# A change to a kernel

A Trainium2 kernel in raw Bass. Each change is traced through the code before it is run; then its result is given, and at the end why.

## The inputs

The reference program's inputs, by name, type and shape:

~~~text
dense_ctx: float32 [512, 16]
ids: int32 [512, 32]
tbl_0: float32 [125000, 32]
tbl_1: float32 [125000, 32]
tbl_2: float32 [1250, 32]
tbl_3: float32 [125000, 32]
tbl_4: float32 [1250, 32]
tbl_5: float32 [1250, 32]
tbl_6: float32 [1000, 32]
tbl_7: float32 [1250, 32]
tbl_8: float32 [1000, 32]
tbl_9: float32 [12500, 32]
tbl_10: float32 [1250, 32]
tbl_11: float32 [125000, 32]
tbl_12: float32 [1000, 32]
tbl_13: float32 [125000, 32]
tbl_14: float32 [125000, 32]
tbl_15: float32 [125000, 32]
tbl_16: float32 [1000, 32]
tbl_17: float32 [1000, 32]
tbl_18: float32 [12500, 32]
tbl_19: float32 [1000, 32]
tbl_20: float32 [1250, 32]
tbl_21: float32 [1000, 32]
tbl_22: float32 [1000, 32]
tbl_23: float32 [1000, 32]
tbl_24: float32 [1000, 32]
tbl_25: float32 [1000, 32]
tbl_26: float32 [1250, 32]
tbl_27: float32 [12500, 32]
tbl_28: float32 [1250, 32]
tbl_29: float32 [1000, 32]
tbl_30: float32 [1000, 32]
tbl_31: float32 [1250, 32]
W_top1: float32 [272, 512]
b_top1: float32 [512]
W_top2: float32 [512, 256]
b_top2: float32 [256]
W_top3: float32 [256, 1]
L0_rec_W0: float32 [1024, 128]
L0_rec_W1: float32 [4096, 128]
~~~

## The kernel

This version passes the check below. Lines that stand in the diff are not repeated here, as marked.

~~~python
from contextlib import ExitStack
import concourse.bass as bass
from concourse import mybir
FP32 = mybir.dt.float32
INT32 = mybir.dt.int32
ALU = mybir.AluOpType
ACT = mybir.ActivationFunctionType
P = 128
B, F, D = 512, 32, 32
J = 128
CTX = 16
N1, N2 = 512, 256
T = B // P
Q = P // D
G = P // Q
HALF = F // 2
# ... lines 17 to 28 stand in the diff
SIDE = P // 2
# ... lines 30 to 35 stand in the diff
        def sbuf(name, shape, dt=FP32):
            return ctx.enter_context(nc.sbuf_tensor(name, shape, dt))
        def sem(name):
            return ctx.enter_context(nc.semaphore(name))
        idx = sbuf("idx", [P, T, F], INT32)
        rows = sbuf("rows", [P, F * D])
# ... lines 42 to 56 stand in the diff
        w0_rows = pairs[:, 0:5, :].rearrange("p g n -> p (g n)")[:, 0:F * F * J // P].rearrange(
            "p (k j) -> p k j", j=J)
# ... lines 59 to 73 stand in the diff
        top2 = sbuf("top2", [P, M1, N2])
        top3 = sbuf("top3", [P, M2])
        bias2 = sbuf("bias2", [P, M2])
        dense = sbuf("dense", [P, T, CTX])
        dense_t = sbuf("dense_t", [CTX + 1, T, P])
        inter = late[:, 0:2 * P].rearrange("p (k x) -> p k x", k=2)
        hid1 = late[:, 2 * P:(2 + M1) * P].rearrange("p (m x) -> p m x", m=M1)
        hid2 = late[:, (2 + M1) * P:(2 + M1 + M2) * P].rearrange("p (m x) -> p m x", m=M2)
        y_row = sbuf("y_row", [1, B])
        psum = ctx.enter_context(nc.psum_tensor("psum", [P, 8, BANK], FP32))
        near_bank, far_bank = ([psum[:, 2 * kind + n, :].rearrange("p (s x h) -> p h s x", s=2, h=F)
                                for n in range(2)] for kind in range(2))
        wide_bank = [psum[:, 4 + n, 0:BANK // 2].rearrange("p (x h) -> p h x", h=F) for n in range(2)]
        def by_side(columns, k):
            return columns.rearrange("p h (s x) -> p h s x", s=2)[:, :, :, k * QS:(k + 1) * QS]
        ps_x = psum[:, 6, 0:2 * P].rearrange("p (k x) -> p k x", k=2)
        ps_h1 = psum[:, 7, :].rearrange("p (m x) -> p m x", m=M1)
        ps_h2 = psum[:, 7, 0:M2 * P].rearrange("p (m x) -> p m x", m=M2)
        ps_y = psum[0:1, 7, M2 * P:(M2 + 1) * P]
        def view(flat, start, *dims):
# ... lines 94 to 109 stand in the diff
        def near_row(s, quarter, i):
            return (s - 1) * F + quarter * (F4 if s < NEXT else F4 // 2) + i
        ids_loaded = sem("ids_loaded")
        w0_loaded = sem("w0_loaded")
        w1_loaded = [sem(f"w1_loaded{n}") for n in range(4)]
        tower_loaded = sem("tower_loaded")
        ident_cleared = sem("ident_cleared")
        ident_ready = sem("ident_ready")
        blocks_cleared = sem("blocks_cleared")
        gathered = [sem(f"gathered{u}") for u in range(4)]
        rows_turned = sem("rows_turned")
        fields_ready = sem("fields_ready")
        products_ready = sem("products_ready")
        squares_ready = sem("squares_ready")
        w0_turned = sem("w0_turned")
        w0_t_saved = sem("w0_t_saved")
        w0_packed = sem("w0_packed")
        dense_loaded = sem("dense_loaded")
        ones_set = sem("ones_set")
        dense_turned = sem("dense_turned")
        dense_saved = sem("dense_saved")
        w_rest_ready = sem("w_rest_ready")
        w0_wrapped = sem("w0_wrapped")
        w_near_ready = sem("w_near_ready")
        near_cleared = sem("near_cleared")
# ... lines 135 to 140 stand in the diff
        v_formed = sem("v_formed")
        v_saved = sem("v_saved")
        v_turned = sem("v_turned")
        v_added = sem("v_added")
        v_square_turned = sem("v_square_turned")
        v_square_saved = sem("v_square_saved")
# ... lines 147 to 153 stand in the diff
        h1_ready = sem("h1_ready")
        h2_summed = sem("h2_summed")
        h2_ready = sem("h2_ready")
        y_summed = sem("y_summed")
        y_saved = sem("y_saved")
        y_stored = sem("y_stored")
# ... lines 160 to 166 stand in the diff
        @block.sync
        def _(sp):
            sp.dma_start(idx[:, :, :], ids.rearrange("p (t f) -> p t f", t=T)).then_inc(ids_loaded, 16)
            sp.dma_start(w0_rows, w0.rearrange("(k p) j -> p k j", p=P)).then_inc(w0_loaded, 16)
            sp.dma_start(dense[:, :, :], dense_ctx.rearrange("(t p) c -> p t c", p=P)).then_inc(dense_loaded, 16)
            w1_v = w1.rearrange("(h m) j -> m h j", m=J)
            for n in range(4):
                part = slice(n * F4, (n + 1) * F4)
                sp.dma_start(w1_sb[:, part, :], w1_v[:, part, :]).then_inc(w1_loaded[n], 16)
            for r in range(Q):
                sp.dma_start(w0_sb[r * F:(r + 1) * F, :, :], w0_v[r]).then_inc(w0_packed, 16)
            with nc.allow_non_contiguous_dma(reason="a few hundred biases"):
                for dst, src in (
                    (top1[:, :, :], w_top1[0:2 * J, :].rearrange("(k p) n -> p k n", p=P)),
                    (top1_ctx[0:CTX, :], w_top1[2 * J:2 * J + CTX, :]),
                    (top1_ctx[CTX:CTX + 1, :], b_top1.unsqueeze(0)),
                    (top2[:, :, :], w_top2.rearrange("(k p) n -> p k n", p=P)),
                    (top3[:, :], w_top3.rearrange("(k p) n -> p (k n)", p=P)),
                    (bias2[:, :], b_top2.rearrange("(k p) -> p k", p=P)),
                ):
# ... lines 187 to 198 stand in the diff
            sp.wait_ge(y_stored, 16)
        @block.gpsimd
        def _(pool):
            nc.gpsimd.memset(ident[:, :], 0.0).then_inc(ident_cleared, 1)
            pool.wait_ge(ident_cleared, 1)
            nc.gpsimd.affine_select(out=ident[:, :], in_=ident[:, :], compare_op=ALU.not_equal, fill=1.0,
                                    base=0, pattern=[[-1, P]], channel_multiplier=1).then_inc(ident_ready, 1)
            pool.wait_ge(ids_loaded, 16)
            for t in range(T):
                for f in range(F):
                    if t and f % F4 == 0:
                        pool.wait_ge(rows_turned, (t - 1) * 4 + f // F4 + 1)
                    pool.indirect_dma_start(rows[:, f * D:(f + 1) * D], None, tables[f],
                                            bass.IndirectOffsetOnAxis(idx[:, t, f:f + 1], 0)
                                            ).then_inc(gathered[f // F4], 16)
        @block.vector
# ... lines 215 to 229 stand in the diff
                    w0_wrap[:, :, :, at:at + n], view(squares[:, :], 0, quarter_step, (F, F4), (1, n)),
                    view(squares[:, :], 0, quarter_step, (1, F4), (F, n)), ALU.add)
            last.then_inc(w0_wrapped, 1)
            dve.wait_ge(w0_wrapped, 1)
            for s in range(1, NEXT + 1):
                n = F4 if s < NEXT else F4 // 2
                start = near_row(s, 0, 0)
                last = nc.vector.tensor_copy(
                    w_near[:, start:start + 4 * n].rearrange("p (u i) -> p u i", u=4),
                    view(squares[:, :], F * F + s, (F4 * WRAP, 4), (WRAP + 1, n)))
            last.then_inc(w_near_ready, 1)
            nc.vector.memset(moved_near[:, :, :], 0.0).then_inc(near_cleared, 1)
            nc.vector.memset(diag_blocks[:, :, :, :], 0.0).then_inc(blocks_cleared, 1)
            left = sums[:, 0:F * LW]
# ... lines 244 to 252 stand in the diff
                    last = nc.vector.tensor_tensor(
                        dst,
# ... lines 255 to 285 stand in the diff
                    nc.vector.transpose(fields[:, u, 0:F4, :].rearrange("p f g -> p (f g)"),
                                        rows[:, u * F4 * D:(u + 1) * F4 * D]).then_inc(rows_turned, 1)
                dve.wait_ge(rows_turned, (t + 1) * 4)
                nc.vector.tensor_copy(fields[:, :, F4:WRAP, :], fields[:, :, 0:NEXT, :]).then_inc(fields_ready, 1)
                dve.wait_ge(fields_ready, t + 1)
            def form_products(n):
                gs = slice(n * G // NP, (n + 1) * G // NP)
                for q in range(Q):
                    own = slice(q * D, (q + 1) * D)
                    nc.vector.tensor_copy(
                        diag_blocks[own, gs, q, :].rearrange("p g (u f) -> p g u f", u=4),
                        fields[own, :, 0:F4, gs].rearrange("p u f g -> p g u f"))
                by_group = fields[:, :, :, gs].rearrange("p u f g -> p g u f")
                for s in range(1, NEXT + 1):
                    n = F4 if s < NEXT else F4 // 2
                    start = near_row(s, 0, 0)
                    nc.vector.tensor_tensor(
                        pairs[:, gs, start:start + 4 * n].rearrange("p g (u i) -> p g u i", u=4),
                        by_group[:, :, :, 0:n], by_group[:, :, :, s:s + n], ALU.mult)
                for half in range(2):
                    start = NEAR + half * SQ
                    shape = [P, G // NP, F4, F4]
                    last = nc.vector.tensor_tensor(
                        pairs[:, gs, start:start + SQ].rearrange("p g (i j) -> p g i j", i=F4),
                        by_group[:, :, 2 * half, 0:F4].unsqueeze(3).to_broadcast(shape),
                        by_group[:, :, 2 * half + 1, 0:F4].unsqueeze(2).to_broadcast(shape), ALU.mult)
                last.then_inc(products_ready, 1)
            def save_quad(t, k):
                dve.wait_ge(quad_formed, t * NQ + k + 1)
                for half in range(2):
                    own = slice(half * SQ, (half + 1) * SQ)
                    last = nc.vector.tensor_copy(by_side(far[own], k),
                                                 far_bank[k % 2][own, (1 - half) * HALF:(2 - half) * HALF])
                last.then_inc(quad_saved_dve, 1)
            dve.wait_ge(blocks_cleared, 1)
            turn_rows(0)
            form_products(0)
            form_products(1)
            for k in range(NQ):
                save_quad(0, k)
                if k + 2 < NP:
                    form_products(k + 2)
                for n in near_banks(k):
                    add_moved(n)
            with dve.Fori(1, T) as t:
                turn_rows(t)
                for n in range(NP):
                    form_products(n)
                dve.wait_ge(x_summed, t)
                for k in range(NQ):
                    save_quad(t, k)
        @block.scalar
# ... lines 338 to 353 stand in the diff
                b = 2 + 2 * (k % 3)
                nc.scalar.copy(sums[:, 2 * k * LW:2 * (k + 1) * LW].rearrange("p (h w) -> p h w", h=2),
# ... lines 356 to 381 stand in the diff
                    nc.scalar.activation(hid1, ps_h1, ACT.Relu).then_inc(h1_ready, 1)
                if k == 1:
                    act.wait_ge(h2_summed, t + 1)
                    for m in range(M2):
                        last = nc.scalar.activation(hid2[:, m, :], ps_h2[:, m, :], ACT.Relu,
                                                    bias=bias2[:, m:m + 1])
                    last.then_inc(h2_ready, 1)
                if k == 2:
                    act.wait_ge(y_summed, t + 1)
                    nc.scalar.copy(y_row[:, bass.ds(t * P, P)], ps_y).then_inc(y_saved, 1)
            def save_x(t):
                act.wait_ge(x_summed, t + 1)
                nc.scalar.copy(inter[:, :, :], ps_x).then_inc(x_saved, 1)
            act.wait_ge(tower_loaded, 16 * 6)
            for k in range(NQ):
                save_quad(0, k)
            with act.Fori(1, T) as t:
                form_squares(t)
# ... lines 400 to 409 stand in the diff
        @block.tensor
        def _(pe):
            def mm(*args, **kw):
# ... lines 413 to 437 stand in the diff
                if k == 2:
# ... lines 439 to 463 stand in the diff
                    pe.wait_ge(v_added, k - 1)
# ... lines 465 to 476 stand in the diff
                    pe.wait_ge(quad_saved_act, t * NQ + k - 1)
                    pe.wait_ge(quad_saved_dve, t * NQ + k - 1)
# ... lines 479 to 513 stand in the diff
                    for m in range(M1):
                        mm(ps_h1[:, m, :], top1_ctx[:, m * P:(m + 1) * P], dense_t[:, bass.ds(t, 1), :],
                           start=m == 0, stop=False, skip_group_check=True)
                    pe.wait_ge(x_saved, t + 1)
                    for m in range(M1):
                        for i in range(2):
                            last = mm(ps_h1[:, m, :], top1[:, i, m * P:(m + 1) * P], inter[:, i, :],
                                      start=False, stop=i == 1, skip_group_check=True)
                    last.then_inc(h1_summed, 1)
                if k == 1:
                    pe.wait_ge(h1_ready, t + 1)
                    for m in range(M2):
                        for i in range(M1):
                            last = mm(ps_h2[:, m, :], top2[:, i, m * P:(m + 1) * P], hid1[:, i, :],
                                      start=i == 0, stop=i == M1 - 1)
                    last.then_inc(h2_summed, 1)
                if k == 2:
                    pe.wait_ge(h2_ready, t + 1)
                    for i in range(M2):
                        last = mm(ps_y, top3[:, i:i + 1], hid2[:, i, :], start=i == 0, stop=i == M2 - 1)
                    last.then_inc(y_summed, 1)
            pe.wait_ge(v_saved, NN + NF)
            pe.wait_ge(tower_loaded, 16 * 6)
            pe.wait_ge(moved_near_ready, 2)
            for k in range(NQ):
                form_quad(0, k, first=k < 2)
                for n in near_banks(k):
                    turn_near(n)
            contract(0, first=True)
# ... lines 543 to 552 stand in the diff
def kernel(**inputs):
    import numpy as np
    import concourse.bacc as bacc
    from concourse.bass_utils import run_bass_kernel_spmd
    nc = bacc.Bacc("TRN2", target_bir_lowering=False, num_devices=1)
    arrays = {}
    def dram(name):
        a = np.ascontiguousarray(inputs[name])
        arrays["in_" + name] = a
        return nc.dram_tensor("in_" + name, a.shape, mybir.dt.from_np(a.dtype), kind="ExternalInput").ap()
    ids = inputs["ids"].reshape(T, 2, NQ, QUAD // 2, Q, F).transpose(4, 2, 1, 3, 0, 5).reshape(P, T * F)
    inputs = {**inputs, "ids": ids}
    tables = [dram(f"tbl_{f}") for f in range(F)]
    args = {name: dram(name) for name in ("dense_ctx", "ids", "W_top1", "b_top1", "W_top2", "b_top2", "W_top3",
                                          "L0_rec_W0", "L0_rec_W1")}
    out = nc.dram_tensor("out", (B, 1), FP32, kind="ExternalOutput").ap()
    build(nc, args["dense_ctx"], args["ids"], tables, args["W_top1"], args["b_top1"], args["W_top2"],
          args["b_top2"], args["W_top3"], args["L0_rec_W0"], args["L0_rec_W1"], out)
    result = run_bass_kernel_spmd(nc, [arrays], core_ids=[0])
    return result.results[0]["out"]
~~~

## The check

Each version is built for the chip and then run in the instruction-level simulator with its race detector on. The run must end, and the outputs must be finite and agree with the reference within bounds. A version can fail by a data race, a semaphore race, a deadlock, NaN or inf, wrong values, a read of memory that it has not written, or a refusal by the build. The simulator fills memory that was never written with NaN and refuses most reads of bytes that still belong to an earlier tile.

## Change 1, to the kernel above

~~~diff
--- before.py
+++ after.py
@@ -17,12 +17,14 @@
 F4 = F // 4
 NEXT = F4 // 2
 WRAP = F4 + NEXT
-NEAR = 4 * F4 * (F4 - 1) // 2
+NEAR_PAIRS = 2 * F4 * (F4 - 1)
+NEAR = NEAR_PAIRS + HALF
 SQ = F4 * F4
 FAR = 2 * SQ
 PAIRS = NEAR + FAR
 CROSS = HALF * HALF
-LW = SQ + CROSS + F
+LW = SQ + CROSS + HALF + SQ
+WIDE = F + HALF
 BANK = 512
 QUAD = BANK // P
 NQ = G // QUAD
@@ -30,6 +32,8 @@
 QS = QUAD * Q // 2
 NP = 4
 HPB = BANK // J
+SQUARED = HALF * F // P
+PACKED = F4 + SQUARED
 M1, M2 = N1 // P, N2 // P
 def build(nc, dense_ctx, ids, tables, w_top1, b_top1, w_top2, b_top2, w_top3, w0, w1, out):
     with ExitStack() as ctx:
@@ -42,15 +46,15 @@
         fields = sbuf("fields", [P, 4, WRAP, G])
         diag_blocks = sbuf("diag_blocks", [P, G, Q, F])
         pairs = sbuf("pairs", [P, G, PAIRS])
-        squares = sbuf("squares", [P, G * 2 * F])
-        squares_v = squares[:, :].rearrange("p (g k f) -> p g k f", g=G, k=2)
+        squares = sbuf("squares", [P, G * WIDE])
+        squares_v = squares[:, :].rearrange("p (g r) -> p g r", g=G)
         sums = sbuf("sums", [P, F * LW + F4 * P])
         at = F * P
-        near = sums[0:NEAR, 0:at].rearrange("p (h x) -> p h x", h=F)
+        near = sums[:, 0:at].rearrange("p (h x) -> p h x", h=F)
         far = sums[:, at:at + HALF * P].rearrange("p (h x) -> p h x", h=HALF)
         at += HALF * P
-        packed = sums[:, at:at + 2 * F4 * P].rearrange("p (k f x) -> p k f x", k=2, f=F4)
-        at += 2 * F4 * P
+        packed = sums[:, at:at + PACKED * P].rearrange("p (f x) -> p f x", f=PACKED)
+        at += PACKED * P
         wide = sums[:, at:at + F * SIDE].rearrange("p (h x) -> p h x", h=F)
         w1_sb = sbuf("w1_sb", [P, F, J])
         w0_sb = sbuf("w0_sb", [P, F4, J])
@@ -59,15 +63,15 @@
         w0_t = squares[:, 0:F * F].rearrange("p (a c) -> p a c", a=F)
         w0_wrap = squares[:, F * F:F * F + F * WRAP].rearrange("p (u a c) -> p u a c", u=4, a=F4)
         w_near = sbuf("w_near", [P, NEAR])
-        w_rest = sbuf("w_rest", [P, FAR + CROSS + F])
+        w_rest = sbuf("w_rest", [P, LW])
         v_near = sbuf("v_near", [P, F, J])
         v_far = sbuf("v_far", [P, HALF, J])
-        v_square = sbuf("v_square", [P, F4, J])
+        v_square = sbuf("v_square", [P, SQUARED, J])
         moved_near = sbuf("moved_near", [P, F, NEAR])
         late = sbuf("late", [P, F4 * P])
         moved_far = [part.rearrange("p (h r) -> p h r", h=F4)
                      for part in (sums[:, F * LW:F * LW + F4 * P], late[:, :])]
-        moved_square = sbuf("moved_square", [P, F4, P])
+        moved_square = sbuf("moved_square", [P, SQUARED, P])
         ident = sbuf("ident", [P, P])
         top1 = sbuf("top1", [P, 2, N1])
         top1_ctx = sbuf("top1_ctx", [CTX + 1, N1])
@@ -94,16 +98,11 @@
             return bass.AP(flat.tensor, flat.offset + start, [flat.ap[0], *dims])
         def left_at(h, a, c):
             a, c = min(a, c), max(a, c)
-            second = h >= HALF
             if a < HALF <= c:
-                at = SQ + a * HALF + c - HALF
-            elif c < HALF:
-                at = a * F4 + c - F4
-            else:
-                at = SQ + CROSS + F + (a - HALF) * F4 + c - HALF - F4
-            return h * LW + at - second * SQ
-        def squares_at(h):
-            return h * LW + SQ + CROSS - (h >= HALF) * SQ
+                return h * LW + SQ + a * HALF + c - HALF
+            if c < HALF:
+                return h * LW + a * F4 + c - F4
+            return h * LW + SQ + CROSS + HALF + (a - HALF) * F4 + c - HALF - F4
         def others(quarter):
             half = quarter // 2
             return ((4 * half + 1 - quarter) * F4, F4), ((1 - half) * HALF, HALF)
@@ -135,6 +134,7 @@
         left_formed = sem("left_formed")
         left_saved = sem("left_saved")
         moved_far_ready = sem("moved_far_ready")
+        own_far_added = sem("own_far_added")
         moved_near_ready = sem("moved_near_ready")
         squares_copied = sem("squares_copied")
         moved_square_ready = sem("moved_square_ready")
@@ -147,7 +147,7 @@
         quad_formed = sem("quad_formed")
         quad_saved_act = sem("quad_saved_act")
         quad_saved_dve = sem("quad_saved_dve")
-        wide_packed = [sem("squares_packed"), sem("fields_packed")]
+        wide_packed = [sem("fields_packed"), sem("squares_packed")]
         x_summed = sem("x_summed")
         x_saved = sem("x_saved")
         h1_summed = sem("h1_summed")
@@ -159,11 +159,15 @@
         y_stored = sem("y_stored")
         block = ctx.enter_context(nc.Block())
         NF, NN = HALF // HPB, F // HPB
-        NEAR_BANKS, FAR_BANKS = (0, 1, 4, 5), (6, 7, 2, 3)
-        PACKS = 16 * 2 * Q
+        NEAR_BANKS, FAR_BANKS, SQUARE_BANK = (0, 1, 4, 5), (4, 5, 7, 0), 1
+        PACKING = (0, F, F4, 0), (F, HALF, SQUARED, F4)
+        PACKS = 16 * 2 * P // F, 16 * 2 * P // HALF
         w0_v = w0.rearrange("(r f c) j -> r c f j", r=Q, f=F4)
+        EARLY = NN // 2
         def near_banks(k):
-            return {0: (), NQ - 2: (NN - 3, NN - 2)}.get(k, (min(k, NN) - 1,) if k < NQ - 1 else (NN - 1,))
+            return (k - 3,) if 0 <= k - 3 < EARLY else ()
+        def turned_bank(k):
+            return 6 + k % 2 if k < EARLY else k - EARLY
         @block.sync
         def _(sp):
             sp.dma_start(idx[:, :, :], ids.rearrange("p (t f) -> p t f", t=T)).then_inc(ids_loaded, 16)
@@ -187,12 +191,12 @@
                     sp.dma_start(dst, src).then_inc(tower_loaded, 16)
             with sp.Fori(0, T) as t:
                 sp.wait_ge(quad_saved_act, t * NQ + NQ)
-                for kind in range(2):
-                    for r in range(Q):
+                for kind, (first, n, width, at) in enumerate(PACKING):
+                    for r in range(P // n):
                         for side in range(2):
-                            start = side * 2 * F + kind * F
-                            sp.dma_start(packed[r * F:(r + 1) * F, kind, :, side * SIDE:(side + 1) * SIDE],
-                                         wide[start:start + F, r * F4:(r + 1) * F4, :]
+                            start = side * SIDE + first
+                            sp.dma_start(packed[r * n:(r + 1) * n, at:at + width, side * SIDE:(side + 1) * SIDE],
+                                         wide[start:start + n, r * width:(r + 1) * width, :]
                                          ).then_inc(wide_packed[kind], 16)
             sp.wait_ge(y_saved, T)
             sp.dma_start(out.rearrange("b o -> o b"), y_row[:, :]).then_inc(y_stored, 16)
@@ -214,16 +218,19 @@
         @block.vector
         def _(dve):
             nc.vector.memset(dense_t[:, :, :], 1.0).then_inc(ones_set, 1)
-            dve.wait_ge(w0_t_saved, 1)
+            dve.wait_ge(w0_turned, 2)
+            nc.vector.tensor_copy(squares[:, BANK:2 * BANK], psum[:, 1, :]).then_inc(w0_t_saved, 1)
+            dve.wait_ge(w0_t_saved, 2)
             swapped = w0_t.rearrange("p a c -> p c a")
             for at, first, second in ((0, (0, F4), (F4, HALF)), (SQ, (0, HALF), (HALF, F)),
-                                      (SQ + CROSS + F, (HALF, HALF + F4), (HALF + F4, F))):
+                                      (LW - SQ, (HALF, HALF + F4), (HALF + F4, F))):
                 a, c = slice(*first), slice(*second)
                 n = (a.stop - a.start) * (c.stop - c.start)
                 nc.vector.tensor_tensor(w_rest[:, at:at + n].rearrange("p (a c) -> p a c", a=a.stop - a.start),
                                         w0_t[:, a, c], swapped[:, a, c], ALU.add)
-            nc.vector.tensor_copy(w_rest[:, SQ + CROSS:SQ + CROSS + F], squares[:, 0:F * F:F + 1]
-                                  ).then_inc(w_rest_ready, 1)
+            nc.vector.tensor_copy(w_rest[:, SQ + CROSS:SQ + CROSS + HALF],
+                                  squares[:, HALF * (F + 1):F * F:F + 1]).then_inc(w_rest_ready, 1)
+            nc.vector.tensor_copy(w_near[:, NEAR_PAIRS:NEAR], squares[:, 0:HALF * F:F + 1])
             quarter_step = (F4 * (F + 1), 4)
             for at, n in ((0, F4), (F4, NEXT)):
                 last = nc.vector.tensor_tensor(
@@ -244,9 +251,7 @@
             def left_view(h, a, c, steps):
                 here = left_at(h, a, c)
                 return view(left, here, *((left_at(h + x, a + y, c + z) - here, n) for (x, y, z), n in steps))
-            dve.wait_ge(near_cleared, 1)
-            for half in range(2):
-                dve.wait_ge(left_saved, (half + 1) * F // 4)
+            def form_moved_far(half):
                 i, j, c = half * HALF, half * HALF + F4, (1 - half) * HALF
                 for n in range(2):
                     dst = moved_far[n][:, :, half * SQ:(half + 1) * SQ].rearrange("p h (i j) -> p h i j", i=F4)
@@ -255,31 +260,63 @@
                         left_view(i, j, c + n * F4, (((0, 0, 1), F4), ((1, 0, 0), F4), ((0, 1, 0), F4))),
                         left_view(j, i, c + n * F4, (((0, 0, 1), F4), ((0, 1, 0), F4), ((1, 0, 0), F4))), ALU.add)
                 last.then_inc(moved_far_ready, 1)
-                for quarter in (2 * half, 2 * half + 1):
-                    for s in range(1, NEXT + 1):
-                        runs = ((0, s, F4 - s), (F4 - s, 0, s)) if s < NEXT else ((0, s, s),)
-                        for i, j, n in runs:
-                            row = near_row(s, quarter, i)
-                            i, j = i + quarter * F4, j + quarter * F4
-                            for c, nc_ in others(quarter):
-                                last = nc.vector.tensor_tensor(
-                                    moved_near[:, c:c + nc_, row:row + n],
-                                    left_view(i, j, c, (((0, 0, 1), nc_), ((1, 1, 0), n) if n > 1 else ((0, 0, 0), 1))),
-                                    left_view(j, i, c, (((0, 0, 1), nc_), ((1, 1, 0), n) if n > 1 else ((0, 0, 0), 1))),
-                                    ALU.add)
-                last.then_inc(moved_near_ready, 1)
+            def add_own_far():
+                for half in range(2):
+                    i, h = half * HALF, (1 - half) * HALF
+                    for n in range(2):
+                        cols = moved_far[n][:, :, half * SQ:(half + 1) * SQ]
+                        last = nc.vector.tensor_tensor(
+                            cols, cols, left_view(h + n * F4, i, i + F4, (((1, 0, 0), F4), ((0, 0, 1), SQ))), ALU.add)
+                return last
+            def form_moved_near(quarter):
+                for s in range(1, NEXT + 1):
+                    runs = ((0, s, F4 - s), (F4 - s, 0, s)) if s < NEXT else ((0, s, s),)
+                    for i, j, n in runs:
+                        row = near_row(s, quarter, i)
+                        i, j = i + quarter * F4, j + quarter * F4
+                        for c, nc_ in others(quarter):
+                            last = nc.vector.tensor_tensor(
+                                moved_near[:, c:c + nc_, row:row + n],
+                                left_view(i, j, c, (((0, 0, 1), nc_), ((1, 1, 0), n) if n > 1 else ((0, 0, 0), 1))),
+                                left_view(j, i, c, (((0, 0, 1), nc_), ((1, 1, 0), n) if n > 1 else ((0, 0, 0), 1))),
+                                ALU.add)
+                return last
+            def form_moved_near_squares():
+                for quarter in range(2):
+                    row, i = NEAR_PAIRS + quarter * F4, quarter * F4
+                    for c, n in others(quarter):
+                        last = nc.vector.tensor_copy(moved_near[:, c:c + n, row:row + F4],
+                                                     left_view(i, i, c, (((0, 0, 1), n), ((1, 1, 0), F4))))
+                return last
+            dve.wait_ge(near_cleared, 1)
+            dve.wait_ge(left_saved, F // 4)
+            form_moved_far(0)
+            for quarter in range(2):
+                form_moved_near(quarter)
+            last = form_moved_near_squares()
+            last.then_inc(moved_near_ready, 1)
+            dve.wait_ge(left_saved, F // 2 * 3 // 4)
+            form_moved_near(2)
+            dve.wait_ge(left_saved, F // 2)
+            form_moved_far(1)
+            dve.wait_ge(moved_far_ready, 2)
+            add_own_far().then_inc(own_far_added, 1)
             dve.wait_ge(squares_copied, 1)
-            for r in range(Q):
-                for i, n in others(r):
-                    cols = moved_square[:, :, r * F + i:r * F + i + n]
+            for quarter in (2, 3):
+                for h, n in others(quarter):
+                    cols = moved_square[:, :, h // SQUARED * HALF:(h + n) // SQUARED * HALF].rearrange(
+                        "p f (r i) -> p r f i", i=HALF)[:, :, :, (quarter - 2) * F4:(quarter - 1) * F4]
+                    i = quarter * F4
                     last = nc.vector.tensor_tensor(
-                        cols, cols, left_view(i, i, r * F4, (((0, 0, 1), F4), ((1, 1, 0), n))), ALU.add)
+                        cols, cols, left_view(i, i, h, (((0, 0, SQUARED), n // SQUARED), ((0, 0, 1), SQUARED),
+                                                        ((1, 1, 0), F4))), ALU.add)
             last.then_inc(moved_square_ready, 1)
+            form_moved_near(3).then_inc(moved_near_ready, 1)
             def add_moved(k):
                 dve.wait_ge(v_saved, k + 1)
                 dve.wait_ge(v_turned, k + 1)
-                v = v_near[0:NEAR, k * HPB:(k + 1) * HPB, :].rearrange("p h j -> p (h j)")
-                nc.vector.tensor_tensor(v, v, psum[0:NEAR, 6 + k % 2, :], ALU.add).then_inc(v_added, 1)
+                v = v_near[:, k * HPB:(k + 1) * HPB, :].rearrange("p h j -> p (h j)")
+                nc.vector.tensor_tensor(v, v, psum[:, turned_bank(k), :], ALU.add).then_inc(v_added, 1)
             def turn_rows(t):
                 for u in range(4):
                     dve.wait_ge(gathered[u], (t + 1) * (16 * F4))
@@ -327,6 +364,8 @@
                     form_products(k + 2)
                 for n in near_banks(k):
                     add_moved(n)
+            for n in range(EARLY, NN):
+                add_moved(n)
             with dve.Fori(1, T) as t:
                 turn_rows(t)
                 for n in range(NP):
@@ -338,16 +377,17 @@
         def _(act):
             def form_squares(t):
                 act.wait_ge(fields_ready, t + 1)
-                source = fields[:, :, 0:F4, :].rearrange("p u f g -> p g u f")
-                for kind, fn in ((0, ACT.Square), (1, ACT.Copy)):
-                    nc.scalar.activation(squares_v[:, :, kind, :].rearrange("p g (u f) -> p g u f", u=4),
-                                         source, fn).then_inc(squares_ready, 1)
+                for dst, quarters, fn in ((pairs[:, :, NEAR_PAIRS:NEAR], slice(0, 2), ACT.Square),
+                                          (squares_v[:, :, F:WIDE], slice(2, 4), ACT.Square),
+                                          (squares_v[:, :, 0:F], slice(0, 4), ACT.Copy)):
+                    nc.scalar.activation(dst.rearrange("p g (u f) -> p g u f", f=F4),
+                                         fields[:, quarters, 0:F4, :].rearrange("p u f g -> p g u f"), fn
+                                         ).then_inc(squares_ready, 1)
             act.wait_ge(w0_turned, 1)
-            nc.scalar.copy(squares[:, 0:F * F], psum[:, 0:2, :].rearrange("p b n -> p (b n)")
-                           ).then_inc(w0_t_saved, 1)
+            nc.scalar.copy(squares[:, 0:BANK], psum[:, 0, :]).then_inc(w0_t_saved, 1)
             act.wait_ge(dense_turned, 1)
             act.wait_ge(ones_set, 1)
-            nc.scalar.copy(dense_t[0:CTX, :, :].rearrange("p t x -> p (t x)"), psum[0:CTX, 2, :]
+            nc.scalar.copy(dense_t[0:CTX, :, :].rearrange("p t x -> p (t x)"), psum[0:CTX, 7, :]
                            ).then_inc(dense_saved, 1)
             for k in range(F // 2):
                 act.wait_ge(left_formed, k + 1)
@@ -356,26 +396,21 @@
                                psum[:, b:b + 2, 0:LW]).then_inc(left_saved, 1)
             act.wait_ge(w_near_ready, 1)
             act.wait_ge(left_saved, F // 2)
-            for r in range(Q):
-                last = nc.scalar.copy(moved_square[:, :, r * F:(r + 1) * F],
-                                      view(sums[:, :], squares_at(r * F4), (LW, F4), (1, F)))
+            last = nc.scalar.copy(moved_square[:, :, :].rearrange("p f (r i) -> p r f i", i=HALF),
+                                  view(sums[:, :], SQ + CROSS, (SQUARED * LW, F // SQUARED), (LW, SQUARED),
+                                       (1, HALF)))
             last.then_inc(squares_copied, 1)
-            for k in range(NN + NF):
-                if k == NN:
-                    form_squares(0)
+            for k in range(NN):
                 act.wait_ge(v_formed, k + 1)
-                if k < NN:
-                    v, bank = v_near[0:NEAR, k * HPB:(k + 1) * HPB, :], NEAR_BANKS[k % 4]
-                else:
-                    v, bank = v_far[:, (k - NN) * HPB:(k - NN + 1) * HPB, :], FAR_BANKS[k - NN]
-                nc.scalar.copy(v.rearrange("p h j -> p (h j)"), psum[0:v.shape[0], bank, :]).then_inc(v_saved, 1)
-            act.wait_ge(v_square_turned, 1)
-            nc.scalar.copy(v_square[:, :, :].rearrange("p h j -> p (h j)"),
-                           psum[:, 6:8, :].rearrange("p b n -> p (b n)")).then_inc(v_square_saved, 1)
+                nc.scalar.copy(v_near[:, k * HPB:(k + 1) * HPB, :].rearrange("p h j -> p (h j)"),
+                               psum[:, NEAR_BANKS[k % 4], :]).then_inc(v_saved, 1)
             def save_quad(t, k):
                 act.wait_ge(quad_formed, t * NQ + k + 1)
-                nc.scalar.copy(by_side(near, k), near_bank[k % 2][0:NEAR])
-                nc.scalar.copy(wide[:, :, k * QS:(k + 1) * QS], wide_bank[k % 2]).then_inc(quad_saved_act, 1)
+                nc.scalar.copy(by_side(near, k), near_bank[k % 2])
+                for side in range(2):
+                    own = slice(side * SIDE, side * SIDE + WIDE)
+                    last = nc.scalar.copy(wide[own, :, k * QS:(k + 1) * QS], wide_bank[k % 2][own])
+                last.then_inc(quad_saved_act, 1)
             def tower_step(k, t):
                 if k == 0:
                     act.wait_ge(h1_summed, t + 1)
@@ -392,18 +427,32 @@
             def save_x(t):
                 act.wait_ge(x_summed, t + 1)
                 nc.scalar.copy(inter[:, :, :], ps_x).then_inc(x_saved, 1)
-            act.wait_ge(tower_loaded, 16 * 6)
+            form_squares(0)
+            act.wait_ge(moved_near_ready, 2)
             for k in range(NQ):
                 save_quad(0, k)
-            with act.Fori(1, T) as t:
-                form_squares(t)
-                save_x(t - 1)
+            for k in range(NF):
+                act.wait_ge(v_formed, NN + k + 1)
+                nc.scalar.copy(v_far[:, k * HPB:(k + 1) * HPB, :].rearrange("p h j -> p (h j)"),
+                               psum[:, FAR_BANKS[k], :]).then_inc(v_saved, 1)
+            act.wait_ge(v_square_turned, 1)
+            nc.scalar.copy(v_square[:, :, :].rearrange("p h j -> p (h j)"), psum[:, SQUARE_BANK, :]
+                           ).then_inc(v_square_saved, 1)
+            form_squares(1)
+            save_x(0)
+            act.wait_ge(tower_loaded, 16 * 6)
+            with act.Fori(1, T - 1) as t:
                 for k in range(NQ):
                     save_quad(t, k)
-                    if k == 5:
-                        tower_step(0, t - 1)
+                tower_step(0, t - 1)
+                form_squares(t + 1)
                 tower_step(1, t - 1)
                 tower_step(2, t - 1)
+                save_x(t)
+            for k in range(NQ):
+                save_quad(T - 1, k)
+            for k in range(3):
+                tower_step(k, T - 2)
             save_x(T - 1)
             for k in range(3):
                 tower_step(k, T - 1)
@@ -413,25 +462,26 @@
                 return nc.tensor.matmul(*args, **kw)
             pe.wait_ge(ident_ready, 1)
             pe.wait_ge(w0_loaded, 16)
-            for k in range(F * F // P):
-                last = nc.tensor.transpose(psum[:, k // QUAD, k % QUAD * P:(k % QUAD + 1) * P],
-                                           w0_rows[:, k, :], ident[:, :])
-            last.then_inc(w0_turned, 1)
+            for n in range(2):
+                for k in range(QUAD):
+                    last = nc.tensor.transpose(psum[:, n, k * P:(k + 1) * P], w0_rows[:, n * QUAD + k, :],
+                                               ident[:, :])
+                last.then_inc(w0_turned, 1)
             pe.wait_ge(dense_loaded, 16)
             for t in range(T):
-                last = nc.tensor.transpose(psum[0:CTX, 2, t * P:(t + 1) * P], dense[:, t, :], ident[:, :])
+                last = nc.tensor.transpose(psum[0:CTX, 7, t * P:(t + 1) * P], dense[:, t, :], ident[:, :])
             last.then_inc(dense_turned, 1)
             pe.wait_ge(w_rest_ready, 1)
-            pe.wait_ge(dense_saved, 1)
             for k in range(F // 2):
                 if 2 * k % F4 == 0:
                     pe.wait_ge(w1_loaded[2 * k // F4], 16)
                 if k >= 3:
                     pe.wait_ge(left_saved, k - 2)
-                start = 0 if 2 * k < HALF else SQ
+                if k == 2:
+                    pe.wait_ge(dense_saved, 1)
                 for n in range(2):
                     last = mm(psum[:, 2 + 2 * (k % 3) + n, 0:LW], w1_sb[:, 2 * k + n, :],
-                              w_rest[:, start:start + LW], start=True, stop=True)
+                              w_rest[:, :], start=True, stop=True)
                 last.then_inc(left_formed, 1)
             pe.wait_ge(w_near_ready, 1)
             for k in range(NN):
@@ -439,38 +489,33 @@
                     pe.wait_ge(left_saved, F // 2 - 2)
                 if k >= 4:
                     pe.wait_ge(v_saved, k - 3)
-                mm(psum[0:NEAR, NEAR_BANKS[k % 4], :], w_near[:, :], w1_sb[:, k * HPB:(k + 1) * HPB, :],
+                mm(psum[:, NEAR_BANKS[k % 4], :], w_near[:, :], w1_sb[:, k * HPB:(k + 1) * HPB, :],
                    start=True, stop=True).then_inc(v_formed, 1)
             pe.wait_ge(left_saved, F // 2)
-            pe.wait_ge(moved_far_ready, 2)
-            for k in range(NF):
-                for half in range(2):
-                    at, h = half * (SQ + CROSS + F), (1 - half) * HALF + k * HPB
-                    mm(psum[half * SQ:(half + 1) * SQ, FAR_BANKS[k], :], w_rest[:, at:at + SQ],
-                       w1_sb[:, h:h + HPB, :], start=True, stop=True)
+            def turn_near(k):
+                if 2 <= k < EARLY:
+                    pe.wait_ge(v_added, k - 1)
+                for n in range(HPB):
+                    last = nc.tensor.transpose(psum[:, turned_bank(k), n * J:(n + 1) * J],
+                                               moved_near[:, k * HPB + n, :], ident[:, :])
+                last.then_inc(v_turned, 1)
+            def turn_far(k):
+                if k == 0:
+                    pe.wait_ge(own_far_added, 1)
                 for n in range(HPB):
                     h = k * HPB + n
-                    last = mm(psum[:, FAR_BANKS[k], n * J:(n + 1) * J], moved_far[h // F4][:, h % F4, :],
-                              ident[:, :], start=False, stop=True, skip_group_check=True)
+                    last = nc.tensor.transpose(psum[:, FAR_BANKS[k], n * J:(n + 1) * J],
+                                               moved_far[h // F4][:, h % F4, :], ident[:, :])
                 last.then_inc(v_formed, 1)
-            pe.wait_ge(v_saved, NN + 2)
-            pe.wait_ge(moved_square_ready, 1)
-            for f in range(F4):
-                last = nc.tensor.transpose(psum[:, 6 + f // HPB, f % HPB * J:(f % HPB + 1) * J],
-                                           moved_square[:, f, :], ident[:, :])
-            last.then_inc(v_square_turned, 1)
-            def turn_near(k):
-                if k >= 2:
-                    pe.wait_ge(v_added, k - 1)
-                else:
-                    pe.wait_ge(v_square_saved, 1)
-                for n in range(HPB):
-                    last = nc.tensor.transpose(psum[0:NEAR, 6 + k % 2, n * J:(n + 1) * J],
-                                               moved_near[:, k * HPB + n, :], ident[:, :])
-                last.then_inc(v_turned, 1)
+            def turn_squares():
+                pe.wait_ge(moved_square_ready, 1)
+                for f in range(SQUARED):
+                    last = nc.tensor.transpose(psum[:, SQUARE_BANK, f * J:(f + 1) * J], moved_square[:, f, :],
+                                               ident[:, :])
+                last.then_inc(v_square_turned, 1)
             def form_quad(t, k, first=False):
                 if k == 0:
-                    pe.wait_ge(squares_ready, 2 * (t + 1))
+                    pe.wait_ge(squares_ready, 3 * (t + 1))
                 if k % (NQ // NP) == 0:
                     pe.wait_ge(products_ready, NP * t + 1 + k // (NQ // NP))
                 if not first:
@@ -479,35 +524,52 @@
                 blocks = diag_blocks[:, k * QUAD:(k + 1) * QUAD, :, :].rearrange("p g q h -> p g (q h)")
                 for n in range(QUAD):
                     g, columns = k * QUAD + n, slice(n * P, (n + 1) * P)
-                    mm(psum[0:NEAR, k % 2, columns], pairs[:, g, 0:NEAR], blocks[:, n, :], start=True, stop=True)
+                    mm(psum[:, k % 2, columns], pairs[:, g, 0:NEAR], blocks[:, n, :], start=True, stop=True)
                     mm(psum[:, 2 + k % 2, columns], pairs[:, g, NEAR:PAIRS], blocks[:, n, :],
                        start=True, stop=True)
                 for n in range(QUAD // 2):
                     for side in range(2):
                         g = side * QUAD // 2 + n
-                        at = (k * QUAD + g) * 2 * F
-                        last = mm(psum[side * 2 * F:(side + 1) * 2 * F, 4 + k % 2, n * P:(n + 1) * P],
-                                  squares[:, at:at + 2 * F], blocks[:, g, :], start=True, stop=True)
+                        last = mm(psum[side * SIDE:side * SIDE + WIDE, 4 + k % 2, n * P:(n + 1) * P],
+                                  squares_v[:, k * QUAD + g, :], blocks[:, g, :], start=True, stop=True)
                 last.then_inc(quad_formed, 1)
-            def contract(t, behind=None, first=False):
+            def contract(t, behind=(), first=False):
+                behind = dict(enumerate(behind))
+                if 0 in behind:
+                    behind[0]()
                 pe.wait_ge(quad_saved_act, (t + 1) * NQ)
                 pe.wait_ge(quad_saved_dve, (t + 1) * NQ)
                 if first:
                     pe.wait_ge(w0_packed, 16 * Q)
+                    for k in range(EARLY, NN):
+                        turn_near(k)
                 for h in range(F):
                     if first and h % HPB == 0:
-                        pe.wait_ge(v_added, h // HPB + 1)
-                    mm(ps_x[:, 1, :], v_near[0:NEAR, h, :], near[:, h, :], start=h == 0, stop=False)
-                if behind is not None:
-                    behind()
+                        k = h // HPB
+                        pe.wait_ge(v_added, k + 1)
+                        if k >= EARLY:
+                            turn_far(k - EARLY)
+                        if k == NN - 1:
+                            turn_squares()
+                    mm(ps_x[:, 1, :], v_near[:, h, :], near[:, h, :], start=h == 0, stop=False)
+                if 1 in behind:
+                    behind[1]()
                 for h in range(HALF):
+                    if first and h % HPB == 0:
+                        pe.wait_ge(v_saved, NN + h // HPB + 1)
                     mm(ps_x[:, 1, :], v_far[:, h, :], far[:, h, :], start=False, stop=False)
-                pe.wait_ge(wide_packed[0], (t + 1) * PACKS)
+                if 2 in behind:
+                    behind[2]()
+                pe.wait_ge(wide_packed[0], (t + 1) * PACKS[0])
                 for f in range(F4):
-                    mm(ps_x[:, 1, :], v_square[:, f, :], packed[:, 0, f, :], start=False, stop=f == F4 - 1)
-                pe.wait_ge(wide_packed[1], (t + 1) * PACKS)
-                for f in range(F4):
-                    last = mm(ps_x[:, 0, :], w0_sb[:, f, :], packed[:, 1, f, :], start=f == 0, stop=f == F4 - 1)
+                    mm(ps_x[:, 0, :], w0_sb[:, f, :], packed[:, f, :], start=False, stop=f == F4 - 1,
+                       skip_group_check=True)
+                if first:
+                    pe.wait_ge(v_square_saved, 1)
+                pe.wait_ge(wide_packed[1], (t + 1) * PACKS[1])
+                for f in range(SQUARED):
+                    last = mm(ps_x[:, 1, :], v_square[:, f, :], packed[:, F4 + f, :], start=False,
+                              stop=f == SQUARED - 1)
                 last.then_inc(x_summed, 1)
             def tower_step(k, t):
                 if k == 0:
@@ -532,7 +594,7 @@
                     for i in range(M2):
                         last = mm(ps_y, top3[:, i:i + 1], hid2[:, i, :], start=i == 0, stop=i == M2 - 1)
                     last.then_inc(y_summed, 1)
-            pe.wait_ge(v_saved, NN + NF)
+            pe.wait_ge(v_saved, NN)
             pe.wait_ge(tower_loaded, 16 * 6)
             pe.wait_ge(moved_near_ready, 2)
             for k in range(NQ):
@@ -543,10 +605,7 @@
             with pe.Fori(1, T) as t:
                 for k in range(NQ):
                     form_quad(t, k)
-                    if k == 4:
-                        tower_step(0, t - 1)
-                tower_step(1, t - 1)
-                contract(t, lambda: tower_step(2, t - 1))
+                contract(t, [lambda k=k: tower_step(k, t - 1) for k in range(3)])
             pe.wait_ge(y_saved, T - 1)
             for k in range(3):
                 tower_step(k, T - 1)
~~~

### Trace

1. Hunks in order.
- Constants: NEAR = 112 + 16 = 128, PAIRS = 256, LW = 64 + 256 + 16 + 64 = 400, WIDE = 48, SQUARED = 4, PACKED = 12.
- Buffers: `pairs`, `squares`, `sums`, `w_rest`, `v_square`, `moved_near` and `moved_square` are resized, and near, packed and wide are re-sliced.
- `left_at` is rewritten and `squares_at` goes. `own_far_added` is added.
- FAR_BANKS become (4,5,7,0), SQUARE_BANK is 1, turned banks are 6,7,6,7,0,1,2,3, and PACKS are (128, 256).
- SP packs 8 field DMAs and 16 square DMAs per t.
- DVE: w0 bank 1 copy, diagonals, moved terms in a new order, `add_own_far`, later `add_moved`.
- ACT: three `form_squares` writes, 48-partition wide saves, new loop order.
- PE: dense goes to bank 7, `w_rest` is used whole, far terms come by transpose, and `contract` is interleaved with the tower.

2. Space is close, so it is added in bytes per partition. idx 512, rows 4096, fields 6144, diag_blocks 16384, pairs 32768, squares 6144 and sums 13824*4 = 55296 give 121344. w1_sb 16384, w0_sb 4096, w_near 512, w_rest 1600, v_near 16384, v_far 8192 and v_square 2048 bring 170560. moved_near 16384, late 4096, moved_square 2048, ident 512, top1 4096, top1_ctx 2048 and top2 4096 bring 203840. top3, bias2, dense, dense_t and y_row add 4368: 208208. The Trainium skill's SBUF page leaves about 208 KiB. It fits, with about 4600 to spare for small padding.

3. Are the aliases large enough? `w0_t` plus `w0_wrap` need 1408 of 1536 elements of `squares`. `w0_rows` needs 1024 of 5*256. In `sums`, near ends at 4096, far at 6144, packed at 7680, wide at 9728. `moved_far[0]` starts at 12800, clear of them.

4. w0 start-up. ACT copies bank 0 at `w0_turned` 1 while PE fills bank 1, a different bank. DVE copies bank 1 at 2. Both increment `w0_t_saved`, but the only wait is 2, which needs both increments. The low diagonal `0:512:33` gives 16 elements, last 495. The high one `528:1024:33` gives 16, last 1023. Both match their widths.

5. Dense in bank 7: left k = 2 writes banks 6,7, and `if k == 2: pe.wait_ge(dense_saved, 1)` precedes it. ACT makes that copy before waiting on `left_formed`, so no cycle forms. The left width is 400 of 512 columns.

6. Do DVE reads of `sums` wait for the right h? `left_saved` 8 covers h 0..15, used by moved far half 0, quarters 0,1 and their squares. 12 covers h 0..23, used by quarter 2. 16 covers the rest. `left_at(16,16,24)` = 16*400 + 336, the last region of `w_rest`. Squares of quarter 1 at c=0: `left_at(8,8,0)` has offset 0, c step 8, (1,1) step LW+1; both follow the layout.

7. `add_own_far` replaces the matmuls removed for own far rows. Half 0, n=1 reads h = 24..31, pairs 0..63. Half 1, n=0 reads h = 0..7, offset 336. Destination column n*8+x is the v_far column of that h. The read-after-write on `moved_far` has `dve.wait_ge(moved_far_ready, 2)`, and PE waits `own_far_added`.

8. Square layout: ACT puts h = r*4+f, i at `[f, r*16+i]`, its source steps being (1600,8), (400,4), (1,16). DVE for quarter 2, h=24 takes r 6,7 and i 0..7 with r step 4; quarter 3, h=16 takes r 4,5 with r step 32. SP puts `wide[start:start+16, r*4:r*4+4]` on rows r*16, the same order. The f/h pairing agrees. Low squares live in `pairs` 112..127, and near rows end at 96+16 = 112, so they are disjoint from DVE's products.

9. Is `left` overwritten early? ACT writes near from offset 0 only after `moved_near_ready` 2. That increment is on `form_moved_near(3)`, the last DVE reader. DVE's far writes follow its wait for `quad_formed`, which PE increments only after its own wait for `moved_near_ready` 2, and they come after ACT's square copy was awaited.

10. V near matmuls: k=2 uses bank 4, last filled by left k=13; the printed wait is 14 saves. Good.

11. Prologue progress. PE turns n=0..3 after quads 3..6. DVE adds them after saves 3..6. turn 2 needs `v_added` 1 (DVE step 3), turn 3 needs 2 (step 4). form_products(2),(3) come at DVE steps 0,1, before quads 4 and 6 need them. No cycle.

12. Suspicion: the h=0 matmul writes bank 6 after only `v_added` 1, while turned 2 sits in bank 6. But `contract` waited `quad_saved_dve` 8, and save 7 is after `add_moved(2)` and `(3)` on DVE's queue. The Trainium skill calls that queue strict FIFO, so the reads are over.

13. Turned 4..7 fill banks 0..3 after all quads were saved. turn_far 0,1 use banks 4,5, saved likewise. turn_far 2 in bank 7 follows `v_added` 7. turn_far 3 in bank 0 and the squares in bank 1 follow `v_added` 8. ACT evacuates these, and PE waits `v_saved` 9..12 and `v_square_saved` before quads of t=1 reuse the banks.

14. Accumulation in bank 6: `ps_x[:, 0]` no longer has a start. h=0 with `start=True` clears the whole bank's bits on all quadrants, as the skill's PSUM page says, and nothing writes columns 0..127 until f=0. So f=0 overwrites and f=1..7 add. Columns 128..255 keep adding. `skip_group_check` is on the unstarted group. How the check treats its `stop` beside the open group is not printed; this stays a small risk.

15. Loop t=1. ACT did `form_squares(1)` and save_x(0) before it. PE forms quads, then tower_step(0,0), whose first write to bank 7 needs earlier readers gone. At t=2 the previous ps_y copy is before ACT's save_quad(2,..), which `form_quad` awaits. `x_saved` is awaited before h=0 overwrites bank 6.

16. ACT blocks in `form_squares(t+1)` on `fields_ready` t+2. DVE reaches turn_rows(t+1) after save_quad(t,7), without needing the tower. PE's tower_step(1) needs only `h1_ready`, issued before that. At the end t=3 ACT saves quads, runs the towers for 2, save_x(3), then the towers for 3; PE's order matches.

17. Overwrites across t: `form_squares(t+1)` follows save_quad(t,7), so PE has finished reading `pairs` and `squares`. near and wide for t+1 follow save_x(t), hence all packing waits. DMA totals 128 and 256 per t are full counts, and the next t's DMAs await new saves.

18. Operands: outputs at partitions 0 and 64 with 48 rows start on quadrants. Partitions 48..63 of `wide` are never written; SP reads 0..47 and 64..111 only. That closes the uninitialised read.

19. Weighing: no fault found. The riskiest access is the h=0 write into bank 6 beside DVE's late adds, closed by `pe.wait_ge(quad_saved_dve, (t + 1) * NQ)`. Remaining doubt lies with the group check and narrow space. The forecast is a pass.

Verdict before the run: it passes the check (chance of passing: 82 in 100).

### Result

The version passed the check.

## Why change 1 passed

A near version failed with a data race:

~~~text
PsumBankConflict: PSUM bank conflict (core 0): Activation READ(psum) and the earlier DVE READ(psum) both use PSUM bank 1, partitions 0-31, and nothing orders them: the earlier instruction is DVE instruction #3 and engine Activation is only synchronized with DVE instructions through #0.
Prior Instruction I-518 : DVE TensorTensor out=[dt.float32@w_rest_set+64:[[400, 128], [1, 256]]] in=[dt.float32@squares_set+16:[[1536, 128], [32, 16], [1, 16]], dt.float32@psum_set+512:[[4096, 128], [1, 16], [32, 16]]] op=AluOpType.add 
[cut]
~~~

From that version to this one (the hunks that bear on the fault; 9 others are left out):

~~~diff
--- before.py
+++ after.py
@@ -216,13 +219,10 @@
         def _(dve):
             nc.vector.memset(dense_t[:, :, :], 1.0).then_inc(ones_set, 1)
-            dve.wait_ge(w0_t_saved, 1)
             dve.wait_ge(w0_turned, 2)
-            w0_turned_t = psum[:, 0:2, :].rearrange("p b (a c) -> p c (b a)", c=F)
-            for at, first, second, swapped in (
-                    (0, (0, F4), (F4, HALF), w0_t.rearrange("p a c -> p c a")),
-                    (SQ, (0, HALF), (HALF, F), w0_turned_t),
-                    (LW - SQ, (HALF, HALF + F4), (HALF + F4, F), w0_turned_t)):
-                if at > SQ:
-                    dve.wait_ge(w0_t_saved, 2)
+            nc.vector.tensor_copy(squares[:, BANK:2 * BANK], psum[:, 1, :]).then_inc(w0_t_saved, 1)
+            dve.wait_ge(w0_t_saved, 2)
+            swapped = w0_t.rearrange("p a c -> p c a")
+            for at, first, second in ((0, (0, F4), (F4, HALF)), (SQ, (0, HALF), (HALF, F)),
+                                      (LW - SQ, (HALF, HALF + F4), (HALF + F4, F))):
                 a, c = slice(*first), slice(*second)
                 n = (a.stop - a.start) * (c.stop - c.start)
@@ -382,7 +384,6 @@
                                          fields[:, quarters, 0:F4, :].rearrange("p u f g -> p g u f"), fn
                                          ).then_inc(squares_ready, 1)
-            for n in range(2):
-                act.wait_ge(w0_turned, n + 1)
-                nc.scalar.copy(squares[:, n * BANK:(n + 1) * BANK], psum[:, n, :]).then_inc(w0_t_saved, 1)
+            act.wait_ge(w0_turned, 1)
+            nc.scalar.copy(squares[:, 0:BANK], psum[:, 0, :]).then_inc(w0_t_saved, 1)
             act.wait_ge(dense_turned, 1)
             act.wait_ge(ones_set, 1)
~~~

The start-up hand-over of `w0` is where the near version broke. There, ACT copied both banks: at `n` = 1 it read `psum[:, n, :]` once `w0_turned` reached 2. DVE, past the same wait, read bank 1 through `w0_turned_t` in its tensor_tensor at offset SQ = 64. Its wait for `w0_t_saved` 2 came only when `at > SQ`, so nothing ordered the two reads. The message names them: DVE I-518 writes `w_rest_set+64` and reads `psum_set+512`, which is bank 1, against an Activation read of bank 1.

This version gives each bank one reader. ACT runs `nc.scalar.copy(squares[:, 0:BANK], psum[:, 0, :])`; DVE runs `nc.vector.tensor_copy(squares[:, BANK:2 * BANK], psum[:, 1, :])`. Then `dve.wait_ge(w0_t_saved, 2)` needs both increments before the adds, and all three adds take both operands from `squares`.

The deciding rule, from the message and the Trainium skill's PSUM page, is that ScalarE and VectorE may not access one bank and quadrant at once, two reads included. The page says such reads raise an error and mostly return wrong data, so the near version would likely harm a chip run (not run). The far and late turned banks keep their order by `v_added`, `quad_saved_act`, `quad_saved_dve` and `v_saved`.

The trace in hindsight. The forecast was right. Step 4 decided it: ACT takes bank 0, DVE bank 1, and the wait for 2 needs both increments. It did not raise read against read on one bank, but its facts exclude it. Step 12 rightly closes bank 6, since `save_quad(0, 7)` follows `add_moved(3)` on DVE. The space sum recounts to 208208 and the banks to 6,7,6,7,0,1,2,3. Step 15 omits bank 7's ACT reader before the first tower step; `v_saved` 11 covers it. Step 10's wait stands under the `if k == 2:` that the kernel prints, and 14 saves cover left k = 13. The pass settles, for the builder and simulator, step 14's doubt about the group check and step 2's about padding; neither says anything of the chip. Step 18's "never written" holds only for the saves of `wide`: the left sums had already written those bytes of `sums` on all partitions, and SP does not read partitions 48..63, so its conclusion stands.

To carry over. When a PSUM evacuation is split between ScalarE and VectorE, list every reader of each bank, and check that two engines reading one bank and quadrant are ordered by a semaphore, or that each bank has only one reader.
